# A change to a kernel

A Trainium2 kernel in raw Bass. Each change is traced through the code before it is run; then its result is given, and at the end why.

## The inputs

From the reference program:

~~~python
kernel_name = 'mk_early_fusion_embed_d1_tok_img768_r4_2223f8'
~~~

The reference program's inputs, by name, type and shape:

~~~text
x: float32 [32, 3, 84, 84]
x_txt: int32 [32, 128]
L0_tok_conv_w: float32 [192, 3, 16, 16]
L0_tok_conv_b: float32 [192]
L0_tok_pos_table: float32 [1024, 192]
L0_txt_turns: float32 [50257, 8]
L0_txt_poly_coeffs: float32 [8, 5, 192]
L0_txt_pos_table: float32 [512, 192]
L0_txt_ln_gamma: float32 [192]
L0_txt_ln_beta: float32 [192]
L0_attn_qkv_w: float32 [576, 192]
L0_attn_qkv_b: float32 [576]
L0_attn_proj_w: float32 [192, 192]
L0_attn_proj_b: float32 [192]
L0_ffn_Wg: float32 [3, 192]
L0_ffn_W1: float32 [3, 192, 768]
L0_ffn_b1: float32 [3, 768]
L0_ffn_W2: float32 [3, 768, 192]
L0_ffn_b2: float32 [3, 192]
~~~

## The kernel

This version passes the check below. Parts that the changes do not touch are left out, as marked.

~~~python
from contextlib import ExitStack
import numpy as np
import concourse.bass as bass
from concourse import mybir
ALU = mybir.AluOpType
ACT = mybir.ActivationFunctionType
F32 = mybir.dt.float32
BF16 = mybir.dt.bfloat16
F16 = mybir.dt.float16
I16 = mybir.dt.int16
U8, U16 = mybir.dt.uint8, mybir.dt.uint16
I32 = mybir.dt.int32
# ... lines 13 to 15 left out
B, NI, NT = 32, 25, 128
N = NI + NT
# ... lines 18 to 26 left out
RT = H + HT
# ... lines 28 to 37 left out
PARTS = 3
# ... lines 39 to 57 left out
def embed(k, m):
# ... lines 59 to 63 left out
    with ExitStack() as st:
# ... lines 65 to 94 left out
        with nc.Block() as block:
# ... lines 96 to 187 left out
            def _(act):
# ... lines 189 to 193 left out
                def normalize(g):
# ... lines 195 to 197 left out
                    for w in range(5):
                        row = 4 * g + w if w < 4 else B + g
                        ins = act.activation(xn[:, g % 2, w, :], Hres[:, row, :], ACT.Identity, scale=rstd2[:, g, w:w + 1], bias=shift2[:, g, w:w + 1])
                    ins.then_inc(xn_ok, 1)
                def collect(g):
                    act.wait_ge(xt_ps, g + 1)
                    for kt in range(2):
                        rows, first = (slice(0, P), g) if kt == 0 else (slice(64 * (g // 4), 64 * (g // 4) + 64), g % 4)
                        cols = xnT[rows, kt, first * 4 * N:(first + 1) * 4 * N].rearrange("p (v n) -> p v n", n=N)
# ... lines 207 to 324 left out
def quant_inputs(k, m):
# ... lines 326 to 328 left out
    with ExitStack() as st:
# ... lines 330 to 344 left out
        with nc.Block() as block:
# ... lines 346 to 352 left out
            def _(act):
# ... lines 354 to 356 left out
                act.activation(xp[:, :], packed, ACT.Identity, scale=inv[:, 1:2]).then_inc(lns, 1)
# ... lines 358 to 422 left out
def heads16(w, kt, first, count):
    return w[:, kt, first * 32:(first + count) * 32].rearrange("p (h f) -> p h f", f=32)[:, :, 0:HD]
def image_cols(x):
    return x.rearrange("p (b n) -> p b n", n=N)[:, :, IW:N]
def range_h(k, m):
    nc = k.nc
    xqT, wqT, wdT = m["xqT"], m["wqT"], m["wdT"]
    TILES, NCH, W, SLOTS, LAG = 5, 6, T // 12, 4, 2
    UNITS = NCH * TILES
    with ExitStack() as st:
# ... lines 433 to 441 left out
        with nc.Block() as block:
# ... lines 443 to 481 left out
            def _(act):
                act.activation(minus[:, :, :], wdT[:, :, :], ACT.Copy, scale=-1.0)
# ... lines 484 to 511 left out
def quant_qkv(k, m):
    nc, d = k.nc, k.d
    xqT, xqI, wqT, qk, vt, vi = (m[x] for x in ("xqT", "xqI", "wqT", "qk", "vt", "vi"))
    NCH, W = B // 2, 2 * N
    with ExitStack() as st:
# ... lines 517 to 530 left out
        with nc.Block() as block:
            @block.tensor
            def _(pe):
# ... lines 534 to 552 left out
                def body(i, z):
# ... lines 554 to 556 left out
                    if not (isinstance(i, int) and i == NCH - 1):
# ... lines 558 to 567 left out
            def _(act):
                with act.Fori(0, NCH) as i:
                    for u in range(2):
                        act.wait_ge(q_prod, i * 2 + u + 1)
                        act.wait_ge(q_done, i * 2 + u + 1)
                        for t in range(3):
                            j = 3 * u + t
                            ins = act.activation(qi[:, u, t, :], pq[:, u, t, 0:W], ACT.Identity, scale=m["ap"][:, j:j + 1], bias=m["biasp"][:, j:j + 1])
                        ins.then_inc(q_int, 1)
            @block.vector
            def _(v):
# ... lines 579 to 607 left out
                def v_limit(z, n, out, scale, pairs):
                    v.wait_ge(v_int, n + 1)
                    whole = v16[:, z, :, :].rearrange("p w (r q f) -> p (w r) q f", q=2, f=HD) if pairs else v16[:, z, :, :].rearrange("p w (h f) -> p (w h) f", f=HD)
                    v.tensor_scalar(out, whole, cap, scale, ALU.min, ALU.mult).then_inc(v_done, 1)
# ... lines 612 to 623 left out
class Stage:
# ... lines 625 to 629 left out
    def free(self, eng, n, u):
        if not (isinstance(n, int) and n < 2):
# ... lines 632 to 640 left out
    def scores_at(self, pe, n, u, i, bank, top=None, pick=None):
        qk = self.m["qk"]
        if top is not None:
            pe.matmul(bank[:, 0:3 * N], top, pick[:, 3 * i:3 * i + 3, :].rearrange("p w n -> p (w n)"), start=True, stop=False, skip_group_check=True)
        for w in range(3):
# ... lines 646 to 648 left out
            mm = pe.matmul(bank[:, w * N:(w + 1) * N], lhs, rhs, start=(top is None), stop=True, skip_group_check=(top is not None))
        mm.then_inc(self.scored, 1)
def range_scores(k, m):
    W, RING, SLOTS = N // 2 + 1, 4, 4
    with ExitStack() as st:
# ... lines 654 to 675 left out
        def early(n, count):
            return isinstance(n, int) and n < count
        slot = lambda u, b: (3 * u + b) % SLOTS
        columns = lambda bank: bank[:, 0:5 * W]
        with k.nc.Block() as block:
# ... lines 681 to 714 left out
            def _(act):
                def negate(n, u):
                    if not early(n, RING):
                        act.wait_ge(summed, (n - RING) * 3 + 3)
                    act.activation(nq[:, u, :, :], qk[:, n, 0:HT, 0:NT], ACT.Copy, scale=-1.0).then_inc(negated, 1)
                def body(n, u):
                    if not (isinstance(n, int) and n + 1 == B):
# ... lines 722 to 740 left out
            def _(pe):
# ... lines 742 to 744 left out
                first, second = slice(0, W), slice(N - W, N)
# ... lines 746 to 748 left out
                def parts(bank):
                    return bank[:, 0:4 * W].rearrange("p (j n) -> p j n", n=W), bank[:, 4 * W:5 * W]
                def differences(n, u, b):
# ... lines 752 to 756 left out
                    if not (isinstance(n, int) and 3 * n + b < SLOTS):
                        pe.wait_ge(seen, n * 3 + b + 1 - SLOTS)
                    for i, (out, (q, minus, keys)) in enumerate(zip(parts(banks[:, slot(u, b), 1, :]), operands(n, u, b))):
                        pe.matmul(out, q, keys(first), start=(i == 0), stop=False, skip_group_check=True)
                        mm = pe.matmul(out, minus, keys(second), start=False, stop=True, skip_group_check=True)
                    mm.then_inc(parted, 1)
                def extremes(n, u, b):
                    pe.wait_ge(split, n * 3 + b + 1)
                    low, high = (parts(banks[:, slot(u, b), i, :]) for i in range(2))
                    for lo, hi, (q, minus, keys) in zip(low, high, operands(n, u, b)):
                        pe.matmul(lo, minus, keys(first), start=False, stop=True, skip_group_check=True)
                        mm = pe.matmul(hi, q, keys(second), start=False, stop=True, skip_group_check=True)
                    mm.then_inc(summed, 1)
                def body(n, u):
                    for b in range(3):
# ... lines 772 to 774 left out
                        elif not early(n, 1):
# ... lines 776 to 784 left out
                v.memset(m["kbflat"][:, :].bitcast(F32), 0.0).then_inc(own_ok, 1)
                v.tensor_tensor(own[:, :], ident[:, 0:RT], ident[:, RT:2 * RT], ALU.add).then_inc(own_ok, 1)
                v.wait_ge(own_ok, 2)
                v.tensor_tensor(own[:, :], own[:, :], ident[:, 2 * RT:3 * RT], ALU.add).then_inc(own_ok, 1)
                v.memset(vbd[:, :, :, :, :], 0.0).then_inc(own_ok, 1)
                def body(n, u):
                    for b in range(3):
                        v.wait_ge(summed, n * 3 + b + 1)
                        v.tensor_reduce(ends[:, :, n, 5 * b:5 * b + 5], banks[:, slot(u, b), :, 0:5 * W].rearrange("p i (t n) -> p i t n", n=W), AX, ALU.max).then_inc(seen, 1)
                rows(v, body)
                v.wait_ge(seen, 3 * B)
                rmax = ends[:, 1, :, :]
                flat = lambda x: x.rearrange("p b t -> p (b t)")
                link(v.tensor_reduce(mm1[:, 0:1], flat(rmax), AX, ALU.max))
                link(v.tensor_reduce(mm1[:, 1:2], flat(ends[:, 0, :, :]), AX, ALU.max))
                qh, qa = m["qh"], m["qa"]
                link(v.tensor_tensor(con[:, 0:1], qh[:, 0:1], qh[:, 0:1], ALU.mult))
                link(v.tensor_scalar(con[:, 0:1], con[:, 0:1], HD ** -0.5, None, ALU.mult))
                v.tensor_scalar(mm1[:, :], mm1[:, :], con[:, 0:1], None, ALU.mult).then_inc(sr, 1)
                v.wait_ge(sred, 3)
                quant_params(v, link, mm2, qa)
                inv = qa[:, 1:2]
                c = lambda i: con[:, i:i + 1]
                whole = flat(ends[:, 0, :, :])
                v.tensor_scalar(c(0), c(0), inv, None, ALU.mult)
                link(v.tensor_scalar(c(1), inv, 0.6931, 0.5, ALU.mult, ALU.add))
                v.tensor_scalar(flat(rmax), flat(rmax), c(0), None, ALU.mult)
                v.tensor_scalar(c(9), qa[:, 3:4], NUDGE, None, ALU.add)
                link(v.tensor_scalar(c(1), c(1), ROUND, ROUND, ALU.add, ALU.subtract))
                v.tensor_scalar(whole, flat(rmax), ROUND, ROUND, ALU.add, ALU.subtract)
                v.tensor_scalar(c(0), c(0), -1.0, None, ALU.mult)
                link(v.tensor_scalar(c(1), c(1), 256.0, None, ALU.min))
                v.reciprocal(c(4), c(0))
                link(v.tensor_scalar(c(8), c(1), -30.0, LEVELS, ALU.mult, ALU.add))
                v.scalar_tensor_tensor(flat(rmax), flat(rmax), NUDGE - 0.5, whole, ALU.add, ALU.max)
                link(v.tensor_scalar(c(8), c(8), 0.0, None, ALU.max))
                link(v.tensor_scalar(flat(rmax), flat(rmax), c(9), c(8), ALU.min, ALU.add))
                link(v.tensor_scalar(flat(rmax), flat(rmax), c(4), None, ALU.mult))
                part = lambda i: m["tops"][:, :, i, :]
                for i in range(PARTS):
                    link(v.tensor_copy(part(i), rmax))
                    if i < PARTS - 1:
                        link(v.tensor_tensor(rmax, rmax, part(i), ALU.subtract))
def attention(k, m):
    NB = RT // 3
    HALF = 8
    CHUNK = 8
    GROUPS = 3
    ROOM = (-1, 0, -2, 1, 2)
    with ExitStack() as st:
        sb = lambda n, s, t=F32: k.sb(n, s, t, st)
        s = m["at_stage"]
        vt, vbd, con, identb = (m[x] for x in ("vt", "vbd", "con", "identb"))
        pick, tops, line = m["pick"], m["tops"], m["line"]
        c = lambda i: con[:, i:i + 1]
        word, pw, oct_ = (sb(x, [P, RT, N], I16) for x in ("word", "pow2", "octave"))
        dist = word[:, :, :].bitcast(U8).rearrange("p t (n two) -> p t n two", two=2)[:, :, :, 0]
        identh, steph = sb("ident_half", [P, P], F16), sb("octave_step", [P, P], F16)
        ex, top = sb("expo", [P, RT, N]), sb("weight_top", [P, RT, N])
        tot, inv = sb("total", [P, RT]), sb("inv_total", [P, RT])
        topT, row_top = sb("top_rows", [P, B // 2, P], BF16), sb("row_top", [P, 2, P], BF16)
        old = m["vi"].rearrange("p g c -> p (g c)")
        vs = old[:, 0:6 * P].rearrange("p (u c) -> p u c", u=2)
        vbs, zero = sb("v_image_row", [P, 2, HT * 4 * HD], BF16), sb("zero_column", [P, 2], BF16)
        pi, pk = sb("p_image", [P, H, 32], BF16), sb("p_both", [P, HT, 32], BF16)
        pall = sb("pT_all", [P, H * N + HT * (P + 32)], BF16)
        ptT = pall[:, 0:H * N].rearrange("p (h n) -> p h n", n=N)
        piT = pall[:, H * N:H * N + HT * P].rearrange("p (t n) -> p t n", n=P)
        pjT = pall[:, H * N + HT * P:H * N + HT * (P + 32)].rearrange("p (t n) -> p t n", n=32)
        high = top[:, :, :].bitcast(BF16).rearrange("p w (n two) -> p w n two", two=2)[:, :, :, 1]
        banks, rem = k.ps("at_banks", [P, 3, 512], F32, st), k.ps("at_rem", [P, 2, 512], F32, st)
        pT, po = k.ps("at_pT", [P, 2, 1024], BF16, st), k.ps("at_out", [P, 512], F32, st)
        sem = lambda *names: (k.sem("at_" + y) for y in names)
        set_up, top_first, topT_ps, topT_sb = sem("set_up", "top_first", "topT_ps", "topT_sb")
        words_set, evicted, oct_done, pw_done, rem_done, sq_done = sem("words_set", "evicted", "oct_done", "pw_done", "rem_done", "sq_done")
        e_done, tot_done, inv_done, w_done, y_done, i_done = sem("e_done", "tot_done", "inv_done", "w_done", "y_done", "i_done")
        pi_done, pj_index, pk_done, pj_done, tr_done, ev_done, pv_done, out_done = sem(
            "pi_done", "pj_index", "pk_done", "pj_done", "tr_done", "ev_done", "pv_done", "out_done")
        pj_loaded, a_done = k.sem("pj_loaded"), k.sem("at_a_done")
        vs_in, top_in = ([k.sem(f"at_{x}{u}") for u in range(2)] for x in ("vs_in", "top_in"))
# ... lines 865 to 870 stand in the diff
            with eng.Fori(2, B // 2 - 1) as i:
                for kk in range(2):
                    body(i, kk)
            for kk in range(4):
                body(B // 2 - 1 + kk // 2, kk % 2)
        def batch(i, kk, lag):
            if isinstance(i, int) and not 0 <= i * 2 + kk - lag < B:
                return None
            return i * 2 + kk - lag, (kk - lag) % 2, i + (kk - lag) // 2
        def first(n, count):
            return isinstance(n, int) and n < count
        def chunks_at(i, kk):
            if not isinstance(i, int) or i > 0:
                return ()
            return ((1,), (2, 3))[kk]
        def rows_of(chunk):
            low = 64 * (chunk // 2)
            return topT[low:low + PARTS * RT, chunk % 2 * CHUNK:(chunk % 2 + 1) * CHUNK, :].rearrange("p n q -> p (n q)")
        with k.nc.Block() as block:
            @block.gpsimd
            def _(pool):
                pool.memset(word[:, :, :], WORD).then_inc(words_set, 1)
            @block.sync
            def _(sp):
                def values(n, u):
                    if not first(n, 2):
                        sp.wait_ge(pv_done, n - 1)
                    sp.dma_start(vs[:, u, :], vt[:, n, :]).then_inc(vs_in[u], 16)
                    sp.dma_start(vbs[:, u, :], vbd[:, n, :, :, :].rearrange("p t j f -> p (t j f)")).then_inc(vs_in[u], 16)
                def row(n, u, upper):
                    s.load(sp, n, u)
                    low = 64 * upper
                    sp.dma_start(row_top[0:PARTS * RT, u, :], topT[low:low + PARTS * RT, n - upper * (B // 2), :]).then_inc(top_in[u], 16)
                    values(n - 2, u)
                for t, x in ((m["pj_raw"], "wproj"), (m["pj_brow"], "projb")):
                    sp.dma_start(t[:, :, :] if x == "wproj" else t[:, :], k.d[x]).then_inc(pj_loaded, 16)
                sp.wait_ge(topT_sb, 1)
                for u in range(2):
                    row(2 + u, u, 0)
                for u in range(2):
                    row(4 + u, u, 0)
                sp.wait_ge(topT_sb, B // CHUNK)
                with sp.Fori(3, B // 4) as i:
                    for u in range(2):
                        row(i * 2 + u, u, 0)
                with sp.Fori(B // 4, B // 2) as i:
                    for u in range(2):
                        row(i * 2 + u, u, 1)
                for u in range(2):
                    values(B - 2 + u, u)
            @block.tensor
            def _(pe):
# ... lines 923 to 928 stand in the diff
                    mm.then_inc(topT_ps, 1)
                def scores(n, u, half, which):
                    for b in which:
                        if b == 0:
                            s.ready(pe, n, half, u)
                            if first(n, 2):
                                pe.wait_ge(top_first, 1)
                            else:
                                pe.wait_ge(top_in[u], half * 16)
                        if not (first(n, 1) and b < 3):
                            pe.wait_ge(evicted, n * NB + ROOM[b])
                        s.scores_at(pe, n, u, b, banks[:, b % 3, :], row_top[:, u, :], pick)
                def remainder(n, u, which):
# ... lines 942 to 950 stand in the diff
                    for g in which:
                        pe.wait_ge(i_done, n * 2 + min(g, 1) + 1)
                        if g == GROUPS - 1:
                            pe.wait_ge(pi_done, n + 1)
                        slot = (u + g) % 2
                        if first(n, 1) and g < 2:
# ... lines 957 to 962 stand in the diff
                            mm = pe.transpose(pT[:, slot, j * P:(j + 1) * P], src, identb[:, :])
                        mm.then_inc(tr_done, 1)
                def weighted(n, u, half):
                    pe.wait_ge(pj_done, n + 1)
                    pe.wait_ge(vs_in[u], half * 32 + 32)
                    if u == 0:
                        if not first(n, 1):
                            pe.wait_ge(out_done, half)
                        pe.matmul(po[:, 0:1], identb[:, :], zero[:, 0:1], start=True, stop=False, skip_group_check=True)
                    block = lambda b: (32 * ((6 * u + b) % 4), (6 * u + b) // 4 * N)
                    for t in range(HT):
                        lhs = vbs[:, u, t * 4 * HD:(t + 1) * 4 * HD]
                        p, q = block(2 * t)
                        pe.matmul(po[p:p + 64, q:q + NT], lhs, piT[:, t, :], start=False, stop=False, skip_group_check=True)
                        pe.matmul(po[p:p + 64, q + NT:q + N], lhs, pjT[:, t, ID:32], start=False, stop=False, skip_group_check=True)
                    for h in (0, 2, 4, 6, 1, 3, 5, 7, 8, 10, 9, 11):
                        p, q = block(h // 2)
                        mm = pe.matmul(po[p:p + 32, q:q + N], vs[:, u, h * 32:h * 32 + 32], ptT[:, h, :],
                                       start=False, stop=(h == H - 1), skip_group_check=True)
                    mm.then_inc(pv_done, 1)
                def body(i, kk):
                    now, last, nxt = batch(i, kk, 0), batch(i, kk, 2), batch(i, kk, -1)
                    if now is not None:
                        n, u, half = now
                        scores(n, u, half, range(3, NB))
                    for chunk in chunks_at(i, kk):
                        turn_tops(chunk)
                    if last is not None:
                        turn(last[0], last[1], (0, 1))
                    if nxt is not None:
                        scores(*nxt, (0,))
                    if last is not None:
                        turn(last[0], last[1], (2,))
                    if nxt is not None:
                        scores(*nxt, (1, 2))
                    if now is not None:
                        remainder(n, u, range(NB))
                    if last is not None:
                        weighted(*last)
                turn_tops(0)
                pe.wait_ge(set_up, 4)
                scores(0, 0, 0, range(0, 3))
                steps(pe, body)
            @block.scalar
            def _(act):
                def keep_tops(chunk):
                    act.wait_ge(topT_ps, chunk + 1)
                    if chunk == 0:
                        act.activation(row_top[0:PARTS * RT, :, :].rearrange("p u q -> p (u q)"), pT[0:PARTS * RT, 0, 0:2 * P], ACT.Copy).then_inc(top_first, 1)
                    act.activation(rows_of(chunk), pT[0:PARTS * RT, chunk % 2, :], ACT.Copy).then_inc(topT_sb, 1)
                rank = lambda out, x: act.activation(out, x.bitcast(I16), ACT.Copy, bias=RANKS)
                def distances(n):
                    if not first(n, 1):
                        act.wait_ge(rem_done, n * NB)
                    for b in range(NB):
                        act.wait_ge(s.scored, n * NB + b + 1)
                        act.activation(dist[:, 3 * b:3 * b + 3, :], banks[:, b % 3, 0:3 * N].rearrange("p (t n) -> p t n", n=N), ACT.Copy, scale=per_step).then_inc(evicted, 1)
                def corner(n):
                    if not first(n, 1):
                        act.wait_ge(tr_done, n * GROUPS)
                        act.wait_ge(pk_done, n)
                    act.wait_ge(i_done, n * 2 + 2)
                    act.activation(pi[:, :, :].bitcast(I16), high[:, 0:H, IW:N].bitcast(I16), ACT.Copy).then_inc(pi_done, 1)
                    rank(pk[:, :, :], high[:, H:RT, IW:N]).then_inc(pj_index, 1)
                def ranks(n, u):
                    if not first(n, 1):
                        act.wait_ge(pv_done, n)
                    for g in range(GROUPS):
                        slot = pT[:, (u + g) % 2, :]
                        act.wait_ge(tr_done, n * GROUPS + g + 1)
                        if g < 2:
                            rank(ptT[:, 6 * g:6 * g + 6, 0:NT], slot[:, 0:6 * P].rearrange("p (h n) -> p h n", n=P)).then_inc(ev_done, 1)
                        else:
                            rank(ptT[:, :, NT:N], slot[:, 0:3 * P].rearrange("p (h n) -> p h n", n=32)[:, :, ID:32])
                            rank(piT[:, :, :], slot[:, 3 * P:6 * P].rearrange("p (t n) -> p t n", n=P)).then_inc(ev_done, 1)
                def both_shares(n):
                    act.wait_ge(inv_done, n + 1)
                    if not first(n, 1):
                        act.wait_ge(pj_index, n)
                    for t in range(H, RT):
                        ins = act.activation(top[:, t, :], ex[:, t, :], ACT.Copy, scale=inv[:, t:t + 1])
                    ins.then_inc(a_done, 1)
                def line_of(n, h):
                    act.wait_ge(w_done, n * 2 + h + 1)
                    if h == 1:
                        act.wait_ge(a_done, n + 1)
                    act.activation(flat(line, halves[h]), flat(top, halves[h]), ACT.Copy, scale=LOWER / 3.0, bias=1.5 * LOWER).then_inc(y_done, 1)
                def squares(n, u, which):
                    if not first(n, 1):
# ... lines 1052 to 1058 stand in the diff
                def body(i, kk):
                    now, mid, last, gone = (batch(i, kk, lag) for lag in range(4))
                    if now is not None:
                        distances(now[0])
                    if gone is not None and gone[1] == 1:
                        collect(gone[0], gone[2])
                    for chunk in chunks_at(i, kk):
                        keep_tops(chunk)
                    if last is not None:
                        corner(last[0])
                        ranks(last[0], last[1])
                    if mid is not None:
                        both_shares(mid[0])
                    for h, which in enumerate(((0, 1), (2, 3, 4))):
                        if mid is not None:
                            line_of(mid[0], h)
                        if now is not None:
                            squares(now[0], now[1], which)
                act.wait_ge(words_set, 1)
                act.wait_ge(set_up, 4)
                per_step = act.alloc_register("per_step")
                act.load(per_step, con[0:1, 0:1].bitcast(I32))
                keep_tops(0)
                steps(act, body)
                collect(B - 1, B // 2 - 1)
            @block.vector
            def _(v):
                link, inv_step = chained(k, v), m["qa"][:, 1:2]
                v.tensor_scalar(c(5), inv_step, 0.96963238 / 0.35815147, 0.5, ALU.mult, ALU.subtract)
                v.tensor_scalar(steph[:, :], identb[:, :], c(1), -0.5, ALU.mult, ALU.mult).then_inc(set_up, 1)
                link(v.tensor_tensor(c(6), inv_step, inv_step, ALU.mult))
                v.tensor_scalar(c(5), c(5), ROUND, ROUND, ALU.add, ALU.subtract)
                v.tensor_copy(identh[:, :], identb[:, :]).then_inc(set_up, 1)
                link(v.tensor_scalar(c(6), c(6), 1.0 / 0.35815147, 0.5, ALU.mult, ALU.subtract))
                v.tensor_scalar(c(5), c(5), 0.5, None, ALU.mult)
                v.tensor_scalar(c(4), c(8), -1.0, 0.5 - WORD, ALU.mult, ALU.add)
                v.reciprocal(c(3), c(1))
                link(v.tensor_scalar(c(6), c(6), ROUND, ROUND, ALU.add, ALU.subtract))
                v.tensor_tensor(c(7), c(5), c(5), ALU.mult)
                v.tensor_scalar(c(4), c(4), c(3), 2047.5, ALU.mult, ALU.add)
                link(v.scalar_tensor_tensor(c(5), c(1), float(WORD), c(5), ALU.mult, ALU.subtract))
                v.tensor_tensor(c(7), c(6), c(7), ALU.subtract)
                link(v.tensor_scalar(c(5), c(5), c(8), float(WORD), ALU.subtract, ALU.subtract))
                v.memset(row_top[:, :, :], 0.0).then_inc(set_up, 1)
                v.memset(zero[:, :], 0.0).then_inc(set_up, 1)
                def body(i, kk):
                    yf, yb, yj = batch(i, kk, 0), batch(i, kk, 1), batch(i, kk, 2)
                    if yf is not None:
                        nf = yf[0]
                    if yb is not None:
                        nb = yb[0]
                        v.wait_ge(pw_done, nb + 1)
                        for t in range(RT):
                            if t % 3 == 0:
                                v.wait_ge(sq_done, nb * NB + t // 3 + 1)
                            ins = v.scalar_tensor_tensor(ex[:, t, :], ex[:, t, :], c(7), pw[:, t, :].bitcast(BF16),
                                                         ALU.add, ALU.mult, accum_out=tot[:, t:t + 1])
                        ins.then_inc(e_done, 1)
                    if yb is not None:
                        v.wait_ge(e_done, nb + 1)
                        v.tensor_scalar(tot[:, :], tot[:, :], LOWER, SHARE, ALU.max, ALU.mult).then_inc(tot_done, 1)
                    if yf is not None:
                        v.wait_ge(evicted, nf * NB + NB)
                        if not first(nf, 1):
                            v.wait_ge(rem_done, nf * NB)
                        v.tensor_scalar(oct_[:, :, :], word[:, :, :], c(3), c(4), ALU.mult, ALU.add).then_inc(oct_done, 1)
                    if yb is not None:
                        v.wait_ge(tot_done, nb + 1)
                        v.reciprocal(inv[:, :], tot[:, :]).then_inc(inv_done, 1)
                    if yf is not None:
                        v.wait_ge(oct_done, nf + 1)
                        v.tensor_scalar(pw[:, :, :], oct_[:, :, :], -128.0, 128.0 * (2048 + 63), ALU.mult, ALU.add).then_inc(pw_done, 1)
                    if yb is not None:
                        v.wait_ge(inv_done, nb + 1)
                        if not first(nb, 1):
                            v.wait_ge(pj_index, nb)
                        for h, half in enumerate(halves):
                            if not first(nb, 1):
                                v.wait_ge(tr_done, nb * GROUPS - 1 + h)
                            heads = slice(half.start, min(half.stop, H))
                            share = inv[:, heads].unsqueeze(2).to_broadcast([P, heads.stop - heads.start, N])
                            v.tensor_tensor(top[:, heads, :], ex[:, heads, :], share, ALU.mult).then_inc(w_done, 1)
                    if yj is not None:
                        nj = yj[0]
                        v.wait_ge(pj_index, nj + 1)
                        if not first(nj, 1):
                            v.wait_ge(pv_done, nj)
                        v.transpose(pjT.rearrange("p t n -> p (t n)"), pk[:, :, :].rearrange("p t n -> p (t n)")).then_inc(pk_done, 1)
                        v.wait_ge(ev_done, nj * GROUPS + GROUPS)
# ... lines 1148 to 1170 left out
def project(k, m):
    ident, identb, qh, qo, qp, wb, diag, brow, ones, top_out, w1h, w1l, w2h, w2l = (
        m[x] for x in ("ident", "identb", "qh", "qo", "qp", "pj_wb", "pj_diag", "pj_brow", "pj_ones", "pj_top", "w1h", "w1l", "w2h", "w2l"))
    PAIRS, CHUNKS, SLOTS = B // 2, 4, 4
    UNITS = PAIRS + G // 2
    WT = 4
    with ExitStack() as st:
        sb = lambda n, s, t=F32: k.sb(n, s, t, st)
        wT = sb("pj_wT", [P, WT, 2 * P], BF16)
        bias, part, onesb = sb("pj_bias", [P, C]), sb("pj_part", [P, PARTS, C], BF16), sb("pj_onesb", [P, P], BF16)
# ... lines 1181 to 1190 left out
        pw, pr, py = k.ps("pj_pw", [P, 1024], BF16, st), k.ps("pj_pr", [P, 512], F32, st), k.ps("pj_py", [P, SLOTS, 512], F32, st)
# ... lines 1192 to 1194 left out
        chunk = lambda a, c: a[:, c * PAIRS // CHUNKS:(c + 1) * PAIRS // CHUNKS, :, :].rearrange("p b t n -> p (b t n)")
        with k.nc.Block() as block:
# ... lines 1197 to 1254 left out
            def _(act):
# ... lines 1256 to 1259 left out
                for c in range(CHUNKS):
                    act.wait_ge(o_int, c + 1)
                    act.activation(chunk(oT, c), chunk(o16, c), ACT.Copy).then_inc(oq, 1)
# ... lines 1263 to 1265 left out
            def _(v):
# ... lines 1267 to 1276 left out
                link(v.reciprocal(bias[:, :], pr[:, 0:C]))
                link(v.tensor_tensor(bias[:, :], bias[:, :], brow[:, :], ALU.mult))
# ... lines 1279 to 1281 left out
                def integers(c):
                    n = PAIRS // CHUNKS * HT * N
                    v.tensor_scalar(chunk(o16, c), flat[:, c * n:(c + 1) * n], inv[:, 0:1], qo[:, 3:4], ALU.mult, ALU.min).then_inc(o_int, 1)
                integers(0)
                link(v.tensor_scalar(bias[:, :], bias[:, :], qo[:, 1:2], None, ALU.mult))
                for i in range(PARTS):
                    link(v.tensor_copy(part[:, i, :], bias[:, :]))
                    if i < PARTS - 1:
                        link(v.tensor_tensor(bias[:, :], bias[:, :], part[:, i, :], ALU.subtract))
# ... lines 1291 to 1315 left out
def ffn_inputs(k, m):
# ... lines 1317 to 1319 left out
    with ExitStack() as st:
# ... lines 1321 to 1341 left out
        with k.nc.Block() as block:
# ... lines 1343 to 1406 left out
            def _(act):
                def normalize(g):
# ... lines 1409 to 1412 left out
                    for w in range(1, 5):
                        row = 4 * g + w if w < 4 else B + g
                        ins = act.activation(xn[:, u, w, :], Hres[:, row, :], ACT.Identity, scale=rstd[:, g, w:w + 1], bias=shift[:, g, w:w + 1])
# ... lines 1416 to 1502 left out
def experts(k, m):
# ... lines 1504 to 1507 left out
    with ExitStack() as st:
# ... lines 1509 to 1528 left out
        def batch(c, kk, lag):
            kk -= lag
            if isinstance(c, int) and not 0 <= c * RING + kk < B:
                return None
            return c * RING + kk, kk % RING, c + kk // RING
        with k.nc.Block() as block:
            @block.sync
            def _(sp):
                def weights(n, u):
                    e = sp.value_load(sel[0:1, ds(n, 1)], min_val=0, max_val=E - 1)
                    if not (isinstance(n, int) and n < SLOTS):
# ... lines 1540 to 1597 left out
            def _(act):
                act.sem_inc(h_act, 2 * FT)
                with act.Fori(0, B // 2) as i:
                    for u in range(2):
                        n = i * 2 + u
                        act.wait_ge(g_room, n + 1)
                        for f in range(FT):
                            if f % 3 == 0:
                                wait_apart(act, h_acc, n * 2 + f // 3 + 1, k.passed)
                            act.activation(g[:, u, f, :], p1[:, u, f // 3, (f % 3) * N:(f % 3 + 1) * N], ACT.Gelu,
                                           bias=b1s[:, f, ds(n, 1)]).then_inc(h_act, 1)
            @block.vector
            def _(v):
# ... lines 1611 to 1626 left out
                def split(c, n, slot):
                    u = slot % 2
                    v.wait_ge(h_act, n * FT + 3 * FT)
                    if not (isinstance(c, int) and n < 2):
# ... lines 1631 to 1719 left out
def layout(i):
# ... lines 1721 to 1752 left out
    for low, first, last in ((0, 0, P), (P, P, C), (2 * P + 64, 0, 64), (3 * P, 64, C)):
        pwr[:C, low:low + last - first] = pj[:, first:last]
# ... lines 1755 to 1781 left out
~~~

## The check

Each version is built for the chip and then run in the instruction-level simulator with its race detector on. The run must end, and the outputs must be finite and agree with the reference within bounds. A version can fail by a data race, a semaphore race, a deadlock, NaN or inf, wrong values, a read of memory that it has not written, or a refusal by the build. The simulator fills memory that was never written with NaN and refuses most reads of bytes that still belong to an earlier tile.

## Change 1, to the kernel above

~~~diff
--- before.py
+++ after.py
@@ -865,6 +865,10 @@
         halves = (slice(0, HALF), slice(HALF, RT))
         flat = lambda a, r: a[:, r, :].rearrange("p w n -> p (w n)")
         bank = lambda a, b: a[:, 3 * b:3 * b + 3, :].rearrange("p w n -> p (w n)")
+        def rem_at(u, b):
+            if b == 2:
+                return pT[:, u, :].bitcast(F32)[:, 0:3 * N]
+            return rem[:, b % 3, 0:3 * N]
         def steps(eng, body):
             for kk in range(4):
                 body(kk // 2, kk % 2)
@@ -923,6 +927,8 @@
                 def turn_tops(chunk):
                     if chunk >= 2:
                         pe.wait_ge(topT_sb, chunk - 1)
+                    if chunk == 2:
+                        pe.wait_ge(sq_done, 3)
                     for j in range(CHUNK):
                         mm = pe.transpose(pT[0:PARTS * RT, chunk % 2, j * P:(j + 1) * P],
                                           tops[:, chunk * CHUNK + j, :, :].rearrange("p i t -> p (i t)"), identb[:, :])
@@ -942,9 +948,13 @@
                     pe.wait_ge(evicted, n * NB + NB)
                     pe.wait_ge(oct_done, n + 1)
                     for b in which:
-                        if not (first(n, 1) and b < 2):
+                        if b > 2:
+                            pe.wait_ge(sq_done, n * NB + b - 2)
+                        elif b == 2 and first(n, 2):
+                            pe.wait_ge(topT_sb, 1 if u == 0 else CHUNK // 2)
+                        elif b < 2 and not first(n, 1):
                             pe.wait_ge(sq_done, n * NB + b - 1)
-                        out = rem[:, (u + b) % 2, 0:3 * N]
+                        out = rem_at(u, b)
                         pe.matmul(out, identh[:, :], bank(word, b).bitcast(F16), start=True, stop=False)
                         pe.matmul(out, steph[:, :], bank(oct_, b).bitcast(F16), start=False, stop=True).then_inc(rem_done, 1)
                 def turn(n, u, which):
@@ -957,6 +967,8 @@
                             pe.wait_ge(topT_sb, 3 + slot)
                         else:
                             pe.wait_ge(ev_done, n * GROUPS + g - 1)
+                        if g == 1:
+                            pe.wait_ge(sq_done, n * NB + NB + 3)
                         for j in range(6):
                             t = 6 * g + j
                             src = high[:, t, 0:NT] if t < RT else pi[:, 4 * (t - RT):4 * (t - RT) + 4, :].rearrange("p j n -> p (j n)")
@@ -1052,7 +1064,7 @@
                         act.wait_ge(w_done, n * 2 - (1 if which[0] == 0 else 0))
                     for b in which:
                         act.wait_ge(rem_done, n * NB + b + 1)
-                        act.activation(bank(ex, b), rem[:, (u + b) % 2, 0:3 * N], ACT.Square, scale=2.0 ** 24, bias=c(5)).then_inc(sq_done, 1)
+                        act.activation(bank(ex, b), rem_at(u, b), ACT.Square, scale=2.0 ** 24, bias=c(5)).then_inc(sq_done, 1)
                 def collect(n, pair):
                     act.wait_ge(pv_done, n + 1)
                     act.activation(out_f32(m)[:, pair, :], po[:, 0:HT * N], ACT.Copy, scale=P_UNIT).then_inc(out_done, 1)
~~~

### Trace

1. Hunks, in order.
   - (a) `rem_at(u, b)` sends b == 2 to `pT[:, u, :]` viewed as F32, columns 0 to 3*N. Other b go to `rem` bank `b % 3`.
   - (b) `turn_tops` gains a wait `sq_done >= 3` for chunk 2.
   - (c) `remainder` gets new waits and writes `rem_at(u, b)`.
   - (d) `turn` with g == 1 gains the wait `sq_done >= n * NB + NB + 3`.
   - (e) `squares` reads `rem_at(u, b)`.
   - Memory and semaphores touched: PSUM `rem` (2 banks), `pT` (2 banks), `sq_done`, `topT_sb`.

2. Shapes. N = 25 + 128 = 153, so 3*N = 459 fp32 = 1836 bytes. `pT` is `[P, 2, 1024]` BF16, which is 2048 bytes per slot, exactly one bank. The bitcast view is 512 fp32, and 459 fit in one bank. A matmul writes fp32 to PSUM and ScalarE reads it, so the operand is legal. `rem` index `b % 3` for b in 0, 1, 3, 4 gives 0, 1, 0, 1, inside the two banks. Every b is written by `remainder` before `squares` waits `rem_done >= n * NB + b + 1`.

3. Reuse of the two `rem` banks. `bank(ex, b)` squares run in order b = 0..4, so square (n, b) leaves `sq_done` at 5n + b + 1.
   - b = 3 waits 5n + 1, which is square (n, 0), the previous user of bank 0.
   - b = 4 waits 5n + 2, which is square (n, 1).
   - For the next batch, b = 0 waits 5n - 1, square (n-1, 3), and b = 1 waits 5n, square (n-1, 4).

   With n = 1 those are 4 and 5. Both banks are protected by `pe.wait_ge(sq_done, n * NB + b - 1)` and `pe.wait_ge(sq_done, n * NB + b - 2)`.

4. First use of `pT` by b = 2. Batch 0 uses slot 0, where chunk 0 was transposed. `keep_tops(0)` reads it and its second activation raises `topT_sb` to 1. The wait for u == 0 is 1, and the ScalarE queue is FIFO, so `top_first` precedes it. Batch 1 uses slot 1, where chunks 1 and 3 went. The wait is CHUNK // 2 = 4, after all four chunks are copied. In step 1 ScalarE runs `keep_tops` for 2 and 3 before any square of batch 1, so this wait is reachable.

5. Chunk 2 over batch 0's remainder. It goes to slot 0 in step 1. `sq_done >= 3` means square (0, 2) has read slot 0. ScalarE does that square in step 0 after `keep_tops(1)`, and the tensor queue issued remainder 0 in step 0, so nothing waits in a circle. Slot 0 is safe there.

6. Turns against remainders. `turn(n)` uses slot (u + g) % 2: g = 0 and g = 2 use slot u, g = 1 uses slot 1 - u. It runs in step n + 2. The last remainder in slot 1 - u is batch n + 1, b = 2, whose square leaves `sq_done` at 5(n+1) + 3. The new wait has exactly that value, so the write side of g = 1 is ordered for a middle batch: n = 10 waits 58, reached by square (11, 2).

7. Now the other direction: does the remainder of batch n wait for the readers of the turn of batch n - 2? Take step 2 (i = 1, kk = 0), n = 2, u = 0, last = 0. The tensor queue issues:
   - `scores` 3, 4 of batch 2;
   - `turn(0, 0, (0, 1))`;
   - `scores(3, …, (0,))`;
   - `turn(0, 0, (2,))`, which fills slot 0 with six transposes;
   - `scores` b = 1, 2 of batch 3;
   - `remainder(2, 0, range(5))`.

   In the remainder, b = 2 with n = 2 meets `if b > 2` false, `elif b == 2 and first(n, 2)` false, and `elif b < 2 …` false. No wait is issued, and `rem_at(0, 2)` is slot 0, with `start=True` overwriting the transposes.

8. Can an earlier wait stand in for it? The reader is `ranks(0, 0)` on ScalarE with g = 2: `rank(ptT[:, :, NT:N], slot[:, 0:3 * P]…)` and `rank(piT[:, :, :], slot[:, 3 * P:6 * P]…)`, the latter raising `ev_done` to 3. Among the waits available on the tensor queue:
   - `evicted >= 15`: raised by `distances(2)`, which ScalarE runs before `corner(0)` and `ranks(0)` in the same step.
   - `oct_done >= 3`: VectorE issues that before its own wait on `ev_done` for batch 0 in the step.
   - b = 0 and b = 1: `sq_done >= 9` and 10, both squares of batch 1, from step 1.
   - turn g = 2: `ev_done >= 1`, only the g = 0 reader.
   - scores of batch 3: `evicted >= 14, 15, 13`, again `distances(2)`.
   - b = 3: `sq_done >= 11`, which would cover it, but it comes after the b = 2 matmuls.

   The `weighted(0)` wait on `pj_done`, which follows the `ev_done` wait on VectorE, also comes after the remainder. The body of `s.ready` is left out; the printed `row` and `values` waits before its load reach back only to earlier `pv_done` values.

9. Consequence. The matmul into `pT[:, 0, :]` and ScalarE's g = 2 reads share one bank with no ordering edge. The Trainium skill's PSUM page says two engines on one bank and quadrant must be ordered, since the hardware neither stalls nor arbitrates. In-order issue on the tensor queue orders only the transposes against the matmul. The same gap recurs for every n from 2 to 31.

10. Last trip of hunk (d). The final step has i = 16, kk = 1, so last = 31. `turn` g = 1 waits `sq_done >= 31 * 5 + 5 + 3` = 163. Squares run for 32 batches of 5, so `sq_done` ends at 160, and there is no batch 32. At n = 30 the wait is 158, which is reached. At n = 31 it never is, so the tensor queue would stop there, with ScalarE waiting on `tr_done` behind it.

11. Hunk (e): `squares` computes its address from the same u and b as the matmul, so both sides agree.

12. Weighing. Two faults stand, and both are structural. The missing wait at b = 2 is met from batch 2 on and is unordered whatever the timing. The unreachable 163 is met only by the g = 1 turn of batch 31. With the detector on, the unordered PSUM access should be reported first. The hang is the alternative if it reports only completed runs. The forecast is a data race on `pT`.

Verdict before the run: it fails with a data race (chance of passing: 2 in 100).

### Result

The version failed with a data race.

~~~text
PsumBankConflict: PSUM bank conflict (core 0): PE WRITE(at_pT) and the earlier Activation READ(at_pT) both use PSUM bank 5, partitions 0-31, and nothing orders them: the earlier instruction is Activation instruction #408 and engine PE is only synchronized with Activation instructions through #405.
Prior Instruction I-5047 : ACT Activation out=[dt.bfloat16@pT_all_set+1836:[[2316, 128], [1, 384]]] in=[dt.int16@at_pT_set+384:[[2048, 128], [1, 384]], 8384.5, 1, 0] func=ActivationFunctionType.Copy  update:S[at_ev_done]++1
Current Instruction I-4231 :  PE Matmult out=[dt.float32@at_pT_set:[[1024, 128], [1, 459]]] in=[dt.float16@word_set+918:[[2295, 128], [1, 459]], dt.float16@ident_half_set:[[128, 128], [1, 128]]] start_tensor_calc=True stop_tensor_calc=False tile_size=(128, 128) tile_position=(0, 0) 
~~~

## Why change 1 failed

Another version passed the same check. Against the failing version:

~~~diff
--- before.py
+++ after.py
@@ -952,6 +952,8 @@
                             pe.wait_ge(sq_done, n * NB + b - 2)
                         elif b == 2 and first(n, 2):
                             pe.wait_ge(topT_sb, 1 if u == 0 else CHUNK // 2)
+                        elif b == 2:
+                            pe.wait_ge(ev_done, n * GROUPS - GROUPS)
                         elif b < 2 and not first(n, 1):
                             pe.wait_ge(sq_done, n * NB + b - 1)
                         out = rem_at(u, b)
@@ -967,7 +969,7 @@
                             pe.wait_ge(topT_sb, 3 + slot)
                         else:
                             pe.wait_ge(ev_done, n * GROUPS + g - 1)
-                        if g == 1:
+                        if g == 1 and not (isinstance(n, int) and n == B - 1):
                             pe.wait_ge(sq_done, n * NB + NB + 3)
                         for j in range(6):
                             t = 6 * g + j
~~~

The message names the pair. The prior instruction reads `at_pT_set+384` and writes `pT_all_set+1836`. With 3 * P = 384 and H * N = 12 * 153 = 1836, it is `rank(piT[:, :, :], slot[:, 3 * P:6 * P]…)`, the g = 2 read of slot 0. The matmul reads `word_set+918`, and 2 * 459 = 918, so it is b = 2 writing `rem_at(0, 2)`, also slot 0.

In step 2 the tensor queue issues `turn(0, 0, (2,))` and then the remainder of batch 2. For b = 2 and n = 2 no branch waits. Its strongest tie to `ranks(0, 0)` is `ev_done >= 1` from turn g = 2, the g = 0 read. Counting back from #408 over g = 2's two activations and g = 1's one, that is likely #405.

The repair adds `pe.wait_ge(ev_done, n * GROUPS - GROUPS)`: 3 for n = 2, exactly the end of batch n - 2's reads. That is a cure. The starting kernel had no such pair, because its remainder wrote only `rem`.

The rule is both in the message and on the PSUM page: two engines on one bank and quadrant must be ordered. On a chip, not run, the matmul could collide with the read or overwrite transposes before they are read.

The trace in hindsight. Step 7 decided it and step 8 excluded substitute waits; the message confirms the exact pair.

One false detail in step 8: the `row` and `values` waits "reach back only to earlier `pv_done` values". Before batch 3's load they are `sp.wait_ge(topT_sb, 1)`, and `values(0)`, the only `values` call before that load, waits on nothing. The conclusion stands, since `topT_sb` says nothing of `ranks`.

Step 8 also rests on left-out lines: `s.ready`, and the increment of `pj_done`. The result settles the first doubt, since the checker found no order.

Step 10's second fault recounts: 31 * 5 + 5 + 3 = 163 against at most 32 * 5 = 160. The failing run stopped at the race, so that hang was not run. The passing version does not have it: `not (isinstance(n, int) and n == B - 1)` skips that wait.

To carry over. When a PSUM bank gains a second writer, check both directions of reuse: the new writer must wait for the old data's last reader on the other engine, and each new wait must be reachable on the last trip.
